# A change to a kernel

A Trainium2 kernel in raw Bass. Each change is traced through the code before it is run; then its result is given, and at the end why.

## The inputs

The reference program's inputs, by name, type and shape:

~~~text
r_dense_features: float32 [512, 128]
ids: int32 [512, 26]
tbl_0: float32 [1000, 128]
tbl_1: float32 [12500, 128]
tbl_2: float32 [1250, 128]
tbl_3: float32 [1000, 128]
tbl_4: float32 [1000, 128]
tbl_5: float32 [1000, 128]
tbl_6: float32 [125000, 128]
tbl_7: float32 [1000, 128]
tbl_8: float32 [1250, 128]
tbl_9: float32 [12500, 128]
tbl_10: float32 [1250, 128]
tbl_11: float32 [1000, 128]
tbl_12: float32 [12500, 128]
tbl_13: float32 [12500, 128]
tbl_14: float32 [12500, 128]
tbl_15: float32 [1000, 128]
tbl_16: float32 [12500, 128]
tbl_17: float32 [1000, 128]
tbl_18: float32 [1000, 128]
tbl_19: float32 [1000, 128]
tbl_20: float32 [12500, 128]
tbl_21: float32 [1000, 128]
tbl_22: float32 [1250, 128]
tbl_23: float32 [1250, 128]
tbl_24: float32 [1250, 128]
tbl_25: float32 [1250, 128]
W_top1: float32 [607, 512]
b_top1: float32 [512]
W_top2: float32 [512, 256]
b_top2: float32 [256]
W_top3: float32 [256, 1]
~~~

## The kernel

This version passes the check below.

~~~python
from contextlib import ExitStack
import concourse.bass as bass
from concourse import mybir
BATCH = 512
FEATURES = 26
DIM = 128
TILE = 128
TILES = BATCH // TILE
HIDDEN1 = 512
HIDDEN2 = 256
SLOT_PITCH = 32
ONEHOT_TABLES = [0, 3, 4, 5, 7]
ONEHOT_ROWS = 1000
SLOTS = FEATURES + 1
GATHERED_TABLES = [f for f in range(FEATURES) if f not in ONEHOT_TABLES]
N_ONEHOT = len(ONEHOT_TABLES)
N_GATHERED = len(GATHERED_TABLES)
DENSE_SLOT = N_ONEHOT
FIRST_GATHERED_SLOT = N_ONEHOT + 1
SLOT_FEATURE = ONEHOT_TABLES + [FEATURES] + GATHERED_TABLES
COLUMNS = SLOTS - 1
PAIR_CHUNKS = -(-COLUMNS // 4)
USED_CHUNKS = [2, 4, 5, 6]
def place_of(f, k):
    if k < 8:
        return 32 * (2 + k // 4) + 8 * (k % 4) + f, PAIR_CHUNKS - 1
    if 12 <= k < 16:
        return 32 * (k % 4) + 16 + f, 2
    return 32 * (k % 4) + f, k // 4
def dlrm_tower(nc, gather_ids, onehot_ids, row_numbers, tables, dense_t, w_pairs, w_dense_a, w_dense_b,
               b1, w2, b2, w3, identity, out):
    F32, I32 = mybir.dt.float32, mybir.dt.int32
    BF16 = mybir.dt.bfloat16
    ALU, ACT = mybir.AluOpType, mybir.ActivationFunctionType
    ROW_CHUNKS = -(-ONEHOT_ROWS // 128)
    LAST_ROWS = ONEHOT_ROWS - 128 * (ROW_CHUNKS - 1)
    PARTS = 3
    BATCH_T = 4
    BATCHES = -(-N_GATHERED // BATCH_T)
    BATCH_SIZE = [min(BATCH_T, N_GATHERED - BATCH_T * b) for b in range(BATCHES)]
    GROUP = 4
    PHASE = 8
    PHASES = TILE // GROUP // PHASE
    CHUNKS1 = HIDDEN1 // 128
    CHUNKS2 = HIDDEN2 // 128
    ctx = ExitStack()
    with ctx:
        def sb(name, shape, dt=F32):
            return ctx.enter_context(nc.sbuf_tensor(name, shape, dt))
        def pb(name, shape):
            return ctx.enter_context(nc.psum_tensor(name, shape, F32))
        def sem(name):
            return ctx.enter_context(nc.semaphore(name))
        gather_idx = sb("gather_idx", [128, TILES, N_GATHERED], I32)
        rows = sb("rows", [128, 2, N_GATHERED, DIM])
        embT = sb("embT", [128, BATCH, SLOT_PITCH])
        pairs = sb("pairs", [128, 2, PAIR_CHUNKS, TILE])
        ident = sb("ident", [128, 128])
        ids_i = sb("ids_i", [128, N_ONEHOT, BATCH], I32)
        row_no = sb("row_no", [128, ROW_CHUNKS])
        table = sb("table", [128, 2, ROW_CHUNKS, DIM])
        rest = sb("rest", [128, 2, ROW_CHUNKS, DIM])
        part = sb("part", [128, 2, PARTS, ROW_CHUNKS, DIM], BF16)
        onehot = sb("onehot", [128, 2, ROW_CHUNKS, BATCH], BF16)
        denseT = sb("denseT", [128, BATCH])
        wp = sb("wp", [128, len(USED_CHUNKS), HIDDEN1])
        wda = sb("wda", [128, HIDDEN1])
        wdb = sb("wdb", [128, HIDDEN1])
        w2s = sb("w2s", [128, CHUNKS1, HIDDEN2])
        w3s = sb("w3s", [128, CHUNKS2])
        b1s = sb("b1s", [128, CHUNKS1])
        b2s = sb("b2s", [128, CHUNKS2])
        h1 = sb("h1", [128, CHUNKS1, TILE])
        h2 = sb("h2", [128, CHUNKS2, TILE])
        y = sb("y", [1, BATCH])
        turned = [pb(f"turned{i}", [128, BATCH_T, TILE]) for i in range(2)]
        dots = [pb(f"dots{i}", [128, PHASE, 128]) for i in range(2)]
        mlp = [pb(f"mlp{i}", [128, 512]) for i in range(2)]
        selected = [dots[i][:, 0:4, :].rearrange("p a b -> p (a b)") for i in range(2)]
        gather_ids_loaded = sem("gather_ids_loaded")
        ident_loaded = sem("ident_loaded")
        row_no_loaded = sem("row_no_loaded")
        onehot_ids_loaded = [sem(f"onehot_ids_loaded{i}") for i in range(N_ONEHOT)]
        table_loaded = [sem(f"table_loaded{i}") for i in range(2)]
        mlp_loaded = sem("mlp_loaded")
        dense_loaded = sem("dense_loaded")
        gathered = [[sem(f"gathered{i}_{b}") for b in range(BATCHES)] for i in range(2)]
        pad_zeroed = sem("pad_zeroed")
        high_ready = sem("high_ready")
        rest_ready = sem("rest_ready")
        mid_ready = sem("mid_ready")
        low_ready = sem("low_ready")
        onehot_ready = sem("onehot_ready")
        table_selected = sem("table_selected")
        table_placed = [sem("table_placed_act"), sem("table_placed_dve")]
        slots_ready = sem("slots_ready")
        weights_added = sem("weights_added")
        transposed = sem("transposed")
        batch_placed = [sem("batch_placed_act"), sem("batch_placed_dve")]
        dots_done = sem("dots_done")
        dots_copied = [sem("dots_copied_act"), sem("dots_copied_dve")]
        folded = sem("folded")
        layer1_done = sem("layer1_done")
        h1_ready = [sem("h1_ready_act"), sem("h1_ready_dve")]
        layer2_done = sem("layer2_done")
        h2_ready = [sem("h2_ready_act"), sem("h2_ready_dve")]
        layer3_done = sem("layer3_done")
        y_ready = sem("y_ready")
        stored = sem("stored")
        PROLOGUE = []
        for i in range(max(N_ONEHOT, BATCHES)):
            if i < N_ONEHOT:
                PROLOGUE.append(("table", 0, i))
            if i < BATCHES:
                PROLOGUE.append(("batch", 0, i))
        STEADY = []
        for t in range(1, TILES):
            p = t - 1
            STEADY += [("dots", p, 0), ("dots", p, 1), ("batch", t, 0), ("dots", p, 2), ("dots", p, 3),
                       ("batch", t, 1), ("layer1", p, 0), ("batch", t, 2), ("layer2", p, 0),
                       ("batch", t, 3), ("layer3", p, 0), ("batch", t, 4), ("batch", t, 5)]
        t = TILES - 1
        EPILOGUE = [("dots", t, i) for i in range(PHASES)] + [("layer1", t, 0), ("layer2", t, 0), ("layer3", t, 0)]
        STEPS = PROLOGUE + STEADY + EPILOGUE
        def batch_no(t, b):
            return t * BATCHES + b
        def placed_by(engine, n):
            return (n + 1 - engine) // 2
        block = ctx.enter_context(nc.Block())
        @block.sync
        def _(sp):
            sp.dma_start(gather_idx[:, :, :], gather_ids).then_inc(gather_ids_loaded, 16)
            full = 128 * (ROW_CHUNKS - 1)
            for i in range(N_ONEHOT):
                if i >= 2:
                    sp.wait_ge(rest_ready, i - 1)
                sp.dma_start(table[:, i % 2, 0:ROW_CHUNKS - 1, :],
                             tables[ONEHOT_TABLES[i]][0:full, :].rearrange("(c p) d -> p c d", p=128)
                             ).then_inc(table_loaded[i % 2], 16)
                if i == 0:
                    sp.wait_ge(pad_zeroed, 1)
                sp.dma_start(table[0:LAST_ROWS, i % 2, ROW_CHUNKS - 1, :],
                             tables[ONEHOT_TABLES[i]][full:ONEHOT_ROWS, :]).then_inc(table_loaded[i % 2], 16)
                if i == 0:
                    sp.dma_start(row_no[:, :], row_numbers).then_inc(row_no_loaded, 16)
                sp.dma_start(ids_i[:, i, :], onehot_ids[i:i + 1, :].broadcast_to([128, BATCH])
                             ).then_inc(onehot_ids_loaded[i], 16)
                if i == 0:
                    sp.dma_start(ident[:, :], identity).then_inc(ident_loaded, 16)
                if i == 1:
                    sp.dma_start(denseT[:, :], dense_t).then_inc(dense_loaded, 16)
            for dst, src in ((wp[:, :, :], w_pairs), (wda[:, :], w_dense_a), (wdb[:, :], w_dense_b),
                             (b1s[:, :], b1), (w2s[:, :, :], w2), (b2s[:, :], b2), (w3s[:, :], w3)):
                sp.dma_start(dst, src).then_inc(mlp_loaded, 16)
            for t in range(TILES):
                for engine in range(2):
                    sp.wait_ge(dots_copied[engine], (t + 1) * PHASES)
                p = pairs[:, t % 2, :, :]
                for k in range(8):
                    to = 32 * (2 + k // 4) + 8 * (k % 4)
                    sp.dma_start(p[to:to + 8, PAIR_CHUNKS - 1, :],
                                 p[32 * (k % 4):32 * (k % 4) + 8, k // 4, :]).then_inc(folded, 16)
                for r in range(4):
                    sp.dma_start(p[32 * r + 16:32 * r + 32, 2, :],
                                 p[32 * r:32 * r + 16, 3, :]).then_inc(folded, 16)
            sp.wait_ge(y_ready, TILES)
            sp.dma_start(out, y[0:1, :]).then_inc(stored, 16)
            sp.wait_ge(stored, 16)
        FOLDS = 12
        MLP_LOADED = 7 * 16
        @block.gpsimd
        def _(pool):
            nc.gpsimd.memset(embT[:, :, SLOTS:SLOT_PITCH], 0.0).then_inc(slots_ready, 1)
            pool.wait_ge(gather_ids_loaded, 16)
            for t in range(TILES):
                for n in range(N_GATHERED):
                    b = n // BATCH_T
                    if t >= 2 and n % BATCH_T == 0:
                        pool.wait_ge(transposed, batch_no(t - 2, b) + 1)
                    pool.indirect_dma_start(
                        out=rows[:, t % 2, n, :], out_offset=None, in_=tables[GATHERED_TABLES[n]][:, :],
                        in_offset=bass.IndirectOffsetOnAxis(ap=gather_idx[:, t, n:n + 1], axis=0),
                    ).then_inc(gathered[t % 2][b], 16)
        def place_table(eng, copy, engine, i):
            eng.wait_ge(table_selected, i + 1)
            copy(embT[:, :, i], selected[i % 2][:, :]).then_inc(table_placed[engine], 1)
        def place_batch(eng, copy, engine, t, b):
            eng.wait_ge(transposed, batch_no(t, b) + 1)
            n, s = BATCH_SIZE[b], FIRST_GATHERED_SLOT + BATCH_T * b
            bank = turned[batch_no(t, b) % 2]
            copy(embT[:, t * TILE:(t + 1) * TILE, s:s + n].rearrange("p b s -> p s b"),
                 bank[:, 0:n, :]).then_inc(batch_placed[engine], 1)
        def copy_dots(eng, copy, engine, t, phase):
            n = t * PHASES + phase
            eng.wait_ge(dots_done, n + 1)
            if t >= 2 and phase == 0:
                eng.wait_ge(layer1_done, t - 1)
            for j in (2 * engine, 2 * engine + 1):
                block_of_j = dots[n % 2][32 * j:32 * j + 32, :, COLUMNS * j:COLUMNS * (j + 1)]
                for r in range(4):
                    c = -(-(COLUMNS - r) // 4)
                    s0 = phase * PHASE * GROUP + j
                    last = copy(
                        pairs[32 * r:32 * r + 32, t % 2, 0:c, s0:s0 + (PHASE - 1) * GROUP + 1:GROUP]
                        .rearrange("p c g -> p g c"),
                        block_of_j[:, :, r::4])
            last.then_inc(dots_copied[engine], 1)
        @block.scalar
        def _(act):
            def copy(dst, src):
                return nc.scalar.copy(dst, src)
            def split_high(i):
                act.wait_ge(table_loaded[i % 2], 32 * (i // 2 + 1))
                if i >= 2:
                    act.wait_ge(table_selected, i - 1)
                nc.scalar.copy(part[:, i % 2, 0, :, :], table[:, i % 2, :, :]).then_inc(high_ready, 1)
            def split_mid(i):
                act.wait_ge(rest_ready, i + 1)
                nc.scalar.copy(part[:, i % 2, 1, :, :], rest[:, i % 2, :, :]).then_inc(mid_ready, 1)
            def step(kind, t, i):
                if kind == "table" and i % 2 == 0:
                    place_table(act, copy, 0, i)
                elif kind == "batch" and batch_no(t, i) % 2 == 0:
                    place_batch(act, copy, 0, t, i)
                elif kind == "dots":
                    copy_dots(act, copy, 0, t, i)
                elif kind == "layer1":
                    if t == 0:
                        act.wait_ge(mlp_loaded, MLP_LOADED)
                    act.wait_ge(layer1_done, t + 1)
                    for m in range(2):
                        last = nc.scalar.activation(h1[:, m, :], mlp[0][:, m * TILE:(m + 1) * TILE], ACT.Relu,
                                                    bias=b1s[:, m:m + 1])
                    last.then_inc(h1_ready[0], 1)
                elif kind == "layer2":
                    act.wait_ge(layer2_done, t + 1)
                    nc.scalar.activation(h2[:, 0, :], mlp[0][:, 0:TILE], ACT.Relu,
                                         bias=b2s[:, 0:1]).then_inc(h2_ready[0], 1)
            split_high(0)
            done = 0
            for i in range(N_ONEHOT):
                if i + 1 < N_ONEHOT:
                    split_high(i + 1)
                split_mid(i)
                if i:
                    step(*PROLOGUE[done])
                    step(*PROLOGUE[done + 1])
                    done += 2
            for s in STEPS[done:]:
                step(*s)
        @block.vector
        def _(dve):
            def copy(dst, src):
                return nc.vector.tensor_copy(dst, src)
            def split_and_onehot(i):
                if i >= 2:
                    dve.wait_ge(table_selected, i - 1)
                dve.wait_ge(onehot_ids_loaded[i], 16)
                for c in range(ROW_CHUNKS):
                    last = nc.vector.tensor_scalar(onehot[:, i % 2, c, :], ids_i[:, i, :], row_no[:, c:c + 1],
                                                   None, ALU.is_equal)
                last.then_inc(onehot_ready, 1)
                dve.wait_ge(high_ready, i + 1)
                nc.vector.tensor_tensor(rest[:, i % 2, :, :], table[:, i % 2, :, :], part[:, i % 2, 0, :, :],
                                        ALU.subtract).then_inc(rest_ready, 1)
                dve.wait_ge(mid_ready, i + 1)
                nc.vector.tensor_tensor(part[:, i % 2, 2, :, :], rest[:, i % 2, :, :], part[:, i % 2, 1, :, :],
                                        ALU.subtract).then_inc(low_ready, 1)
            def step(kind, t, i):
                if kind == "table" and i % 2 == 1:
                    place_table(dve, copy, 1, i)
                elif kind == "batch" and batch_no(t, i) % 2 == 1:
                    place_batch(dve, copy, 1, t, i)
                elif kind == "dots":
                    copy_dots(dve, copy, 1, t, i)
                elif kind == "layer1":
                    dve.wait_ge(layer1_done, t + 1)
                    if t == 0:
                        dve.wait_ge(mlp_loaded, MLP_LOADED)
                    for m in range(2, 4):
                        last = nc.vector.tensor_scalar(h1[:, m, :], mlp[1][:, (m - 2) * TILE:(m - 1) * TILE],
                                                       b1s[:, m:m + 1], 0.0, ALU.add, ALU.max)
                    last.then_inc(h1_ready[1], 1)
                elif kind == "layer2":
                    dve.wait_ge(layer2_done, t + 1)
                    nc.vector.tensor_scalar(h2[:, 1, :], mlp[1][:, 0:TILE], b2s[:, 1:2], 0.0,
                                            ALU.add, ALU.max).then_inc(h2_ready[1], 1)
                elif kind == "layer3":
                    dve.wait_ge(layer3_done, t + 1)
                    nc.vector.tensor_copy(y[0:1, t * TILE:(t + 1) * TILE], mlp[0][0:1, 256:256 + TILE]
                                          ).then_inc(y_ready, 1)
            nc.vector.memset(table[:, :, ROW_CHUNKS - 1, :], 0.0).then_inc(pad_zeroed, 1)
            dve.wait_ge(row_no_loaded, 16)
            split_and_onehot(0)
            dve.wait_ge(dense_loaded, 16)
            nc.vector.tensor_copy(embT[:, :, DENSE_SLOT], denseT[:, :]).then_inc(slots_ready, 1)
            done = 0
            for i in range(1, N_ONEHOT):
                split_and_onehot(i)
                step(*PROLOGUE[done])
                step(*PROLOGUE[done + 1])
                done += 2
            dve.wait_ge(mlp_loaded, MLP_LOADED)
            nc.vector.tensor_tensor(wda[:, :], wda[:, :], wdb[:, :], ALU.add).then_inc(weights_added, 1)
            for s in STEPS[done:]:
                step(*s)
        @block.tensor
        def _(pe):
            def step(kind, t, i):
                if kind == "table":
                    pe.wait_ge(onehot_ready, i + 1)
                    if i >= 2:
                        pe.wait_ge(table_placed[i % 2], i // 2)
                    n = ROW_CHUNKS * PARTS
                    for m in range(n):
                        q, c = divmod(m, ROW_CHUNKS)
                        if c == 0:
                            pe.wait_ge((high_ready, mid_ready, low_ready)[q], i + 1)
                        last = nc.tensor.matmul(selected[i % 2][:, :], part[:, i % 2, q, c, :],
                                                onehot[:, i % 2, c, :], start=(m == 0), stop=(m == n - 1))
                    last.then_inc(table_selected, 1)
                elif kind == "batch":
                    n = batch_no(t, i)
                    if n == 0:
                        pe.wait_ge(ident_loaded, 16)
                    pe.wait_ge(gathered[t % 2][i], 16 * BATCH_SIZE[i] * (t // 2 + 1))
                    if n >= 2:
                        pe.wait_ge(batch_placed[n % 2], n // 2)
                    for m in range(BATCH_SIZE[i]):
                        last = nc.tensor.transpose(turned[n % 2][:, m, :], rows[:, t % 2, BATCH_T * i + m, :],
                                                   ident[:, :])
                    last.then_inc(transposed, 1)
                elif kind == "dots":
                    n = t * PHASES + i
                    if i == 0:
                        for engine in range(2):
                            pe.wait_ge(batch_placed[engine], placed_by(engine, batch_no(t + 1, 0)))
                            pe.wait_ge(table_placed[engine], placed_by(engine, N_ONEHOT))
                        pe.wait_ge(slots_ready, 2)
                    if n >= 2:
                        for engine in range(2):
                            pe.wait_ge(dots_copied[engine], n - 1)
                    for g in range(PHASE):
                        s = t * TILE + (i * PHASE + g) * GROUP
                        last = nc.tensor.matmul(dots[n % 2][:, g, 0:GROUP * COLUMNS], embT[:, s:s + GROUP, :],
                                                embT[:, s:s + GROUP, 1:SLOTS], start=True, stop=True)
                    last.then_inc(dots_done, 1)
                elif kind == "layer1":
                    if t == 0:
                        pe.wait_ge(mlp_loaded, MLP_LOADED)
                        pe.wait_ge(weights_added, 1)
                    if t >= 1:
                        pe.wait_ge(y_ready, t)
                    for m in range(CHUNKS1):
                        dst = mlp[m // 2][:, (m % 2) * TILE:(m % 2 + 1) * TILE]
                        cols = slice(128 * m, 128 * (m + 1))
                        nc.tensor.matmul(dst, wda[:, cols], denseT[:, t * TILE:(t + 1) * TILE],
                                         start=True, stop=False)
                        if m == 0:
                            for engine in range(2):
                                pe.wait_ge(dots_copied[engine], (t + 1) * PHASES)
                            pe.wait_ge(folded, (t + 1) * FOLDS * 16)
                        for u, c in enumerate(USED_CHUNKS):
                            last = nc.tensor.matmul(dst, wp[:, u, cols], pairs[:, t % 2, c, :],
                                                    start=False, stop=(c == USED_CHUNKS[-1]))
                    last.then_inc(layer1_done, 1)
                elif kind == "layer2":
                    for engine in range(2):
                        pe.wait_ge(h1_ready[engine], t + 1)
                    for m in range(CHUNKS2):
                        for c in range(CHUNKS1):
                            last = nc.tensor.matmul(mlp[m][:, 0:TILE], w2s[:, c, 128 * m:128 * (m + 1)],
                                                    h1[:, c, :], start=(c == 0), stop=(c == CHUNKS1 - 1))
                    last.then_inc(layer2_done, 1)
                elif kind == "layer3":
                    for engine in range(2):
                        pe.wait_ge(h2_ready[engine], t + 1)
                    for c in range(CHUNKS2):
                        last = nc.tensor.matmul(mlp[0][0:1, 256:256 + TILE], w3s[:, c:c + 1], h2[:, c, :],
                                                start=(c == 0), stop=(c == CHUNKS2 - 1))
                    last.then_inc(layer3_done, 1)
            for s in STEPS:
                step(*s)
def pair_row(a, b):
    a, b = min(a, b), max(a, b)
    if b == FEATURES:
        return DIM + a
    return DIM + FEATURES + a * (2 * FEATURES - a - 1) // 2 + b - a - 1
def kernel(**inputs):
    import numpy as np
    import concourse.bacc as bacc
    from concourse.bass_utils import run_bass_kernel_spmd
    ids = np.asarray(inputs["ids"])
    w1 = np.asarray(inputs["W_top1"])
    place = np.full((128, len(USED_CHUNKS)), w1.shape[0])
    for k in range(COLUMNS):
        for f in range(k + 1):
            partition, chunk = place_of(f, k)
            place[partition, USED_CHUNKS.index(chunk)] = pair_row(SLOT_FEATURE[f], SLOT_FEATURE[k + 1])
    padded = np.concatenate([w1, np.zeros((1, HIDDEN1), w1.dtype)])
    arrays = {
        "gather_ids": ids[:, GATHERED_TABLES].reshape(TILES, TILE, N_GATHERED).transpose(1, 0, 2),
        "onehot_ids": ids[:, ONEHOT_TABLES].T,
        "row_numbers": np.arange(128)[:, None].astype(np.float32) + 128 * np.arange(-(-ONEHOT_ROWS // 128), dtype=np.float32),
        "dense_t": np.asarray(inputs["r_dense_features"]).T,
        "w_pairs": padded[place],
        "w_dense_a": w1[0:DIM],
        "w_dense_b": w1[w1.shape[0] - DIM:],
        "b1": np.asarray(inputs["b_top1"]).reshape(-1, 128).T,
        "w2": np.asarray(inputs["W_top2"]).reshape(-1, 128, HIDDEN2).transpose(1, 0, 2),
        "b2": np.asarray(inputs["b_top2"]).reshape(-1, 128).T,
        "w3": np.asarray(inputs["W_top3"]).reshape(-1, 128).T,
        "identity": np.eye(128, dtype=np.float32),
    }
    arrays |= {f"tbl_{f}": np.asarray(inputs[f"tbl_{f}"]) for f in range(FEATURES)}
    arrays = {n: np.ascontiguousarray(a) for n, a in arrays.items()}
    nc = bacc.Bacc("TRN2", target_bir_lowering=False, num_devices=1)
    aps = {n: nc.dram_tensor(n, a.shape, mybir.dt.from_np(a.dtype), kind="ExternalInput").ap()
           for n, a in arrays.items()}
    out = nc.dram_tensor("out", (1, BATCH), mybir.dt.float32, kind="ExternalOutput").ap()
    dlrm_tower(nc, aps["gather_ids"], aps["onehot_ids"], aps["row_numbers"],
               [aps[f"tbl_{f}"] for f in range(FEATURES)], aps["dense_t"], aps["w_pairs"], aps["w_dense_a"],
               aps["w_dense_b"], aps["b1"], aps["w2"], aps["b2"], aps["w3"], aps["identity"], out)
    r = run_bass_kernel_spmd(nc, [arrays], core_ids=[0])
    return r.results[0]["out"].reshape(BATCH, 1)
~~~

## The check

Each version is built for the chip and then run in the instruction-level simulator with its race detector on. The run must end, and the outputs must be finite and agree with the reference within bounds. A version can fail by a data race, a semaphore race, a deadlock, NaN or inf, wrong values, a read of memory that it has not written, or a refusal by the build. The simulator fills memory that was never written with NaN and refuses most reads of bytes that still belong to an earlier tile.

## Change 1, to the kernel above

~~~diff
--- before.py
+++ after.py
@@ -30,7 +30,7 @@
 def dlrm_tower(nc, gather_ids, onehot_ids, row_numbers, tables, dense_t, w_pairs, w_dense_a, w_dense_b,
                b1, w2, b2, w3, identity, out):
     F32, I32 = mybir.dt.float32, mybir.dt.int32
-    BF16 = mybir.dt.bfloat16
+    BF16, F16 = mybir.dt.bfloat16, mybir.dt.float16
     ALU, ACT = mybir.AluOpType, mybir.ActivationFunctionType
     ROW_CHUNKS = -(-ONEHOT_ROWS // 128)
     LAST_ROWS = ONEHOT_ROWS - 128 * (ROW_CHUNKS - 1)
@@ -39,8 +39,13 @@
     BATCHES = -(-N_GATHERED // BATCH_T)
     BATCH_SIZE = [min(BATCH_T, N_GATHERED - BATCH_T * b) for b in range(BATCHES)]
     GROUP = 4
-    PHASE = 8
-    PHASES = TILE // GROUP // PHASE
+    GROUPS = TILE // GROUP
+    EARLY = 16
+    DOTS = [(t, 0, COLUMNS, g, 8, 128) for t in range(TILES - 1) for g in range(0, GROUPS, 8)]
+    DOTS += [(TILES - 1, 0, EARLY, g, 16, 64) for g in range(0, GROUPS, 16)]
+    DOTS += [(TILES - 1, EARLY, COLUMNS, g, 16, 64) for g in range(0, GROUPS, 16)]
+    EARLY_BATCHES = -(-(EARLY + 1 - FIRST_GATHERED_SLOT) // BATCH_T)
+    EARLY_SLOTS = FIRST_GATHERED_SLOT + BATCH_T * EARLY_BATCHES
     CHUNKS1 = HIDDEN1 // 128
     CHUNKS2 = HIDDEN2 // 128
     ctx = ExitStack()
@@ -57,6 +62,7 @@
         pairs = sb("pairs", [128, 2, PAIR_CHUNKS, TILE])
         ident = sb("ident", [128, 128])
         ids_i = sb("ids_i", [128, N_ONEHOT, BATCH], I32)
+        ids_h = sb("ids_h", [128, N_ONEHOT, BATCH], F16)
         row_no = sb("row_no", [128, ROW_CHUNKS])
         table = sb("table", [128, 2, ROW_CHUNKS, DIM])
         rest = sb("rest", [128, 2, ROW_CHUNKS, DIM])
@@ -74,9 +80,9 @@
         h2 = sb("h2", [128, CHUNKS2, TILE])
         y = sb("y", [1, BATCH])
         turned = [pb(f"turned{i}", [128, BATCH_T, TILE]) for i in range(2)]
-        dots = [pb(f"dots{i}", [128, PHASE, 128]) for i in range(2)]
+        dots = [pb(f"dots{i}", [128, 1024]) for i in range(2)]
         mlp = [pb(f"mlp{i}", [128, 512]) for i in range(2)]
-        selected = [dots[i][:, 0:4, :].rearrange("p a b -> p (a b)") for i in range(2)]
+        selected = [dots[i][:, 0:512] for i in range(2)]
         gather_ids_loaded = sem("gather_ids_loaded")
         ident_loaded = sem("ident_loaded")
         row_no_loaded = sem("row_no_loaded")
@@ -86,6 +92,7 @@
         dense_loaded = sem("dense_loaded")
         gathered = [[sem(f"gathered{i}_{b}") for b in range(BATCHES)] for i in range(2)]
         pad_zeroed = sem("pad_zeroed")
+        ids_half = sem("ids_half")
         high_ready = sem("high_ready")
         rest_ready = sem("rest_ready")
         mid_ready = sem("mid_ready")
@@ -113,15 +120,20 @@
                 PROLOGUE.append(("table", 0, i))
             if i < BATCHES:
                 PROLOGUE.append(("batch", 0, i))
-        STEADY = []
-        for t in range(1, TILES):
-            p = t - 1
-            STEADY += [("dots", p, 0), ("dots", p, 1), ("batch", t, 0), ("dots", p, 2), ("dots", p, 3),
-                       ("batch", t, 1), ("layer1", p, 0), ("batch", t, 2), ("layer2", p, 0),
-                       ("batch", t, 3), ("layer3", p, 0), ("batch", t, 4), ("batch", t, 5)]
-        t = TILES - 1
-        EPILOGUE = [("dots", t, i) for i in range(PHASES)] + [("layer1", t, 0), ("layer2", t, 0), ("layer3", t, 0)]
-        STEPS = PROLOGUE + STEADY + EPILOGUE
+        def steps(text):
+            names = {"D": "dots", "B": "batch", "P": "layer1_dense", "L": "layer1", "M": "layer2", "Y": "layer3"}
+            return [(names[w[0]], *map(int, w[1:].split("."))) for w in text.split()]
+        STEPS = PROLOGUE + steps("""
+            D0.0 B1.0 D0.1 B1.1 D0.2 B1.2 D0.3 B1.3 B1.4 B1.5
+            D1.0 D1.1 P0.0 L0.0 B2.0 D1.2 M0.0 D1.3 B2.1 Y0.0 B2.2 B2.3 P1.0 L1.0 B2.4 M1.0 B2.5 Y1.0
+            D2.0 D2.1 B3.0 D2.2 D2.3 B3.1 B3.2 D3.0 D3.1 B3.3 P2.0 L2.0 B3.4 M2.0 P3.0 Y2.0 B3.5
+            D3.2 D3.3 L3.0 M3.0 Y3.0""")
+        def dots_no(t, i):
+            return [n for n, d in enumerate(DOTS) if d[0] == t][i]
+        def folds_after(t):
+            return max(n for n, d in enumerate(DOTS) if d[0] == t and d[1] < EARLY) + 1
+        def dots_after(t):
+            return max(n for n, d in enumerate(DOTS) if d[0] == t) + 1
         def batch_no(t, b):
             return t * BATCHES + b
         def placed_by(engine, n):
@@ -131,7 +143,13 @@
         def _(sp):
             sp.dma_start(gather_idx[:, :, :], gather_ids).then_inc(gather_ids_loaded, 16)
             full = 128 * (ROW_CHUNKS - 1)
+            sp.dma_start(ids_i[:, 0, :], onehot_ids[0:1, :].broadcast_to([128, BATCH])
+                         ).then_inc(onehot_ids_loaded[0], 16)
+            sp.dma_start(row_no[:, :], row_numbers).then_inc(row_no_loaded, 16)
             for i in range(N_ONEHOT):
+                if i >= 1:
+                    sp.dma_start(ids_i[:, i, :], onehot_ids[i:i + 1, :].broadcast_to([128, BATCH])
+                                 ).then_inc(onehot_ids_loaded[i], 16)
                 if i >= 2:
                     sp.wait_ge(rest_ready, i - 1)
                 sp.dma_start(table[:, i % 2, 0:ROW_CHUNKS - 1, :],
@@ -142,10 +160,6 @@
                 sp.dma_start(table[0:LAST_ROWS, i % 2, ROW_CHUNKS - 1, :],
                              tables[ONEHOT_TABLES[i]][full:ONEHOT_ROWS, :]).then_inc(table_loaded[i % 2], 16)
                 if i == 0:
-                    sp.dma_start(row_no[:, :], row_numbers).then_inc(row_no_loaded, 16)
-                sp.dma_start(ids_i[:, i, :], onehot_ids[i:i + 1, :].broadcast_to([128, BATCH])
-                             ).then_inc(onehot_ids_loaded[i], 16)
-                if i == 0:
                     sp.dma_start(ident[:, :], identity).then_inc(ident_loaded, 16)
                 if i == 1:
                     sp.dma_start(denseT[:, :], dense_t).then_inc(dense_loaded, 16)
@@ -154,7 +168,7 @@
                 sp.dma_start(dst, src).then_inc(mlp_loaded, 16)
             for t in range(TILES):
                 for engine in range(2):
-                    sp.wait_ge(dots_copied[engine], (t + 1) * PHASES)
+                    sp.wait_ge(dots_copied[engine], folds_after(t))
                 p = pairs[:, t % 2, :, :]
                 for k in range(8):
                     to = 32 * (2 + k // 4) + 8 * (k % 4)
@@ -190,18 +204,20 @@
             bank = turned[batch_no(t, b) % 2]
             copy(embT[:, t * TILE:(t + 1) * TILE, s:s + n].rearrange("p b s -> p s b"),
                  bank[:, 0:n, :]).then_inc(batch_placed[engine], 1)
-        def copy_dots(eng, copy, engine, t, phase):
-            n = t * PHASES + phase
+        def copy_dots(eng, copy, engine, t, i):
+            n = dots_no(t, i)
+            _, k0, k1, g0, groups, pitch = DOTS[n]
             eng.wait_ge(dots_done, n + 1)
-            if t >= 2 and phase == 0:
+            if t >= 2 and i == 0:
                 eng.wait_ge(layer1_done, t - 1)
+            bank = dots[n % 2][:, 0:groups * pitch].rearrange("p (g x) -> p g x", x=pitch)
             for j in (2 * engine, 2 * engine + 1):
-                block_of_j = dots[n % 2][32 * j:32 * j + 32, :, COLUMNS * j:COLUMNS * (j + 1)]
+                block_of_j = bank[32 * j:32 * j + 32, :, (k1 - k0) * j:(k1 - k0) * (j + 1)]
                 for r in range(4):
-                    c = -(-(COLUMNS - r) // 4)
-                    s0 = phase * PHASE * GROUP + j
+                    c0, c1 = k0 // 4, -(-(k1 - r) // 4)
+                    s0 = g0 * GROUP + j
                     last = copy(
-                        pairs[32 * r:32 * r + 32, t % 2, 0:c, s0:s0 + (PHASE - 1) * GROUP + 1:GROUP]
+                        pairs[32 * r:32 * r + 32, t % 2, c0:c1, s0:s0 + (groups - 1) * GROUP + 1:GROUP]
                         .rearrange("p c g -> p g c"),
                         block_of_j[:, :, r::4])
             last.then_inc(dots_copied[engine], 1)
@@ -209,6 +225,9 @@
         def _(act):
             def copy(dst, src):
                 return nc.scalar.copy(dst, src)
+            def halve_ids(i):
+                act.wait_ge(onehot_ids_loaded[i], 16)
+                nc.scalar.copy(ids_h[:, i, :], ids_i[:, i, :]).then_inc(ids_half, 1)
             def split_high(i):
                 act.wait_ge(table_loaded[i % 2], 32 * (i // 2 + 1))
                 if i >= 2:
@@ -236,10 +255,12 @@
                     act.wait_ge(layer2_done, t + 1)
                     nc.scalar.activation(h2[:, 0, :], mlp[0][:, 0:TILE], ACT.Relu,
                                          bias=b2s[:, 0:1]).then_inc(h2_ready[0], 1)
+            halve_ids(0)
             split_high(0)
             done = 0
             for i in range(N_ONEHOT):
                 if i + 1 < N_ONEHOT:
+                    halve_ids(i + 1)
                     split_high(i + 1)
                 split_mid(i)
                 if i:
@@ -255,9 +276,9 @@
             def split_and_onehot(i):
                 if i >= 2:
                     dve.wait_ge(table_selected, i - 1)
-                dve.wait_ge(onehot_ids_loaded[i], 16)
+                dve.wait_ge(ids_half, i + 1)
                 for c in range(ROW_CHUNKS):
-                    last = nc.vector.tensor_scalar(onehot[:, i % 2, c, :], ids_i[:, i, :], row_no[:, c:c + 1],
+                    last = nc.vector.tensor_scalar(onehot[:, i % 2, c, :], ids_h[:, i, :], row_no[:, c:c + 1],
                                                    None, ALU.is_equal)
                 last.then_inc(onehot_ready, 1)
                 dve.wait_ge(high_ready, i + 1)
@@ -300,12 +321,17 @@
                 step(*PROLOGUE[done])
                 step(*PROLOGUE[done + 1])
                 done += 2
+            nc.vector.memset(embT[:, (TILES - 1) * TILE:, EARLY_SLOTS:SLOTS], 0.0).then_inc(slots_ready, 1)
             dve.wait_ge(mlp_loaded, MLP_LOADED)
             nc.vector.tensor_tensor(wda[:, :], wda[:, :], wdb[:, :], ALU.add).then_inc(weights_added, 1)
             for s in STEPS[done:]:
                 step(*s)
         @block.tensor
         def _(pe):
+            def cols(m):
+                return slice(128 * m, 128 * (m + 1))
+            def hidden(m):
+                return mlp[m // 2][:, (m % 2) * TILE:(m % 2 + 1) * TILE]
             def step(kind, t, i):
                 if kind == "table":
                     pe.wait_ge(onehot_ready, i + 1)
@@ -331,38 +357,47 @@
                                                    ident[:, :])
                     last.then_inc(transposed, 1)
                 elif kind == "dots":
-                    n = t * PHASES + i
-                    if i == 0:
+                    n = dots_no(t, i)
+                    _, k0, k1, g0, groups, pitch = DOTS[n]
+                    batches = EARLY_BATCHES if k1 == EARLY else BATCHES
+                    for engine in range(2):
+                        pe.wait_ge(batch_placed[engine], placed_by(engine, batch_no(t, batches)))
+                    if n == 0:
                         for engine in range(2):
-                            pe.wait_ge(batch_placed[engine], placed_by(engine, batch_no(t + 1, 0)))
                             pe.wait_ge(table_placed[engine], placed_by(engine, N_ONEHOT))
-                        pe.wait_ge(slots_ready, 2)
+                        pe.wait_ge(slots_ready, 3)
                     if n >= 2:
                         for engine in range(2):
                             pe.wait_ge(dots_copied[engine], n - 1)
-                    for g in range(PHASE):
-                        s = t * TILE + (i * PHASE + g) * GROUP
-                        last = nc.tensor.matmul(dots[n % 2][:, g, 0:GROUP * COLUMNS], embT[:, s:s + GROUP, :],
-                                                embT[:, s:s + GROUP, 1:SLOTS], start=True, stop=True)
+                    width = GROUP * (k1 - k0)
+                    for g in range(groups):
+                        s = t * TILE + (g0 + g) * GROUP
+                        last = nc.tensor.matmul(dots[n % 2][:, g * pitch:g * pitch + width],
+                                                embT[:, s:s + GROUP, :], embT[:, s:s + GROUP, 1 + k0:1 + k1],
+                                                start=True, stop=True)
                     last.then_inc(dots_done, 1)
-                elif kind == "layer1":
+                elif kind == "layer1_dense":
                     if t == 0:
                         pe.wait_ge(mlp_loaded, MLP_LOADED)
                         pe.wait_ge(weights_added, 1)
                     if t >= 1:
                         pe.wait_ge(y_ready, t)
                     for m in range(CHUNKS1):
-                        dst = mlp[m // 2][:, (m % 2) * TILE:(m % 2 + 1) * TILE]
-                        cols = slice(128 * m, 128 * (m + 1))
-                        nc.tensor.matmul(dst, wda[:, cols], denseT[:, t * TILE:(t + 1) * TILE],
-                                         start=True, stop=False)
-                        if m == 0:
-                            for engine in range(2):
-                                pe.wait_ge(dots_copied[engine], (t + 1) * PHASES)
-                            pe.wait_ge(folded, (t + 1) * FOLDS * 16)
+                        nc.tensor.matmul(hidden(m), wda[:, cols(m)], denseT[:, t * TILE:(t + 1) * TILE],
+                                         start=(m % 2 == 0), stop=False, skip_group_check=True)
+                    pe.wait_ge(folded, (t + 1) * FOLDS * 16)
+                    for m in range(CHUNKS1):
+                        nc.tensor.matmul(hidden(m), wp[:, 0, cols(m)], pairs[:, t % 2, USED_CHUNKS[0], :],
+                                         start=False, stop=False, skip_group_check=True)
+                elif kind == "layer1":
+                    for engine in range(2):
+                        pe.wait_ge(dots_copied[engine], dots_after(t))
+                    for m in range(CHUNKS1):
                         for u, c in enumerate(USED_CHUNKS):
-                            last = nc.tensor.matmul(dst, wp[:, u, cols], pairs[:, t % 2, c, :],
-                                                    start=False, stop=(c == USED_CHUNKS[-1]))
+                            if u:
+                                last = nc.tensor.matmul(hidden(m), wp[:, u, cols(m)], pairs[:, t % 2, c, :],
+                                                        start=False, stop=(c == USED_CHUNKS[-1]),
+                                                        skip_group_check=True)
                     last.then_inc(layer1_done, 1)
                 elif kind == "layer2":
                     for engine in range(2):
~~~

### Trace

1. The diff, hunk by hunk.
 - Constants: `F16`; a `DOTS` table replaces PHASE/PHASES; `EARLY`, `EARLY_BATCHES`, `EARLY_SLOTS` are new.
 - Buffers: `ids_h` in fp16 (5 KiB' per partition); `dots` becomes [128, 1024]; `selected` is its first 512 columns.
 - Semaphore `ids_half`.
 - `STEPS` is rewritten as text, with a new kind `layer1_dense` (P); `dots_no`, `folds_after`, `dots_after` are new.
 - SP: ids and row_no loads move earlier; the fold wait becomes `folds_after(t)`.
 - `copy_dots` takes column and group ranges.
 - ACT: `halve_ids`. DVE: reads `ids_h`; a new memset of embT.
 - PE: dots by table; layer1 split in two, with new start flags.

2. Numbers. COLUMNS = 26, FIRST_GATHERED_SLOT = 6, N_GATHERED = 21, BATCHES = 6. EARLY_BATCHES = ceil((17-6)/4) = 3, EARLY_SLOTS = 18. DOTS holds 0..11 for tiles 0..2, 12 and 13 for the early columns of tile 3, 14 and 15 for the late ones. `folds_after` gives 4, 8, 12, 14; `dots_after` gives 4, 8, 12, 16. `ids_h` is 5·512·2 = 5120 bytes per partition; the growth is small.

3. Is the fp16 compare exact? Ids run below 1000 and fp16 holds integers to 2048, while the Trainium skill says the Vector engine computes in fp32 after conversion. `halve_ids(i)` increments `ids_half` in order on ACT, and DVE waits `i + 1` before its first read. `row_no` is still guarded by `dve.wait_ge(row_no_loaded, 16)`. Closed.

4. Does the new memset clash with placements? It writes samples 384..511, slots 18..26, on DVE. ACT later places batch 22 into slots 22..25. The chain is memset, `slots_ready` 3 (pad, dense, memset), PE wait at n == 0, transposes of B3.4, `transposed`, ACT wait. `pe.wait_ge(slots_ready, 3)` is the line that orders it.

5. D3.0 and D3.1 read all 32 slots of tile 3 as stationary operand: are any unwritten? Batches 18..20 are awaited: `placed_by(0, 21)` = 11, `placed_by(1, 21)` = 10. Slots 18..26 are zeros from the memset and 27..31 from the Pool memset. The B3.3 placement must not overwrite slots under the read; it waits on a transpose that PE issues after D3.1, and matmuls complete in order according to the Trainium skill's TensorE page. Closed.

6. PSUM shapes. Pitch 128 with width 104, and pitch 64 with width 64 or 40: 512 is a multiple of either pitch, so no matmul crosses a 2 KiB bank. Copy shapes: early, c0 = 0, c1 = 4 for every r, against 16 columns taken `r::4`, giving 4. Late, r = 0: chunks 4..6, columns 0, 4, 8, three each; r = 2: chunks 4..5, columns 2 and 6, two each. Shapes agree.

7. Folding tile 3 after only its early columns: folds read chunks 0, 1, 3, all written by DOTS 12 and 13, and write chunk 2 partitions in the upper halves and chunk 6 partitions 64..127. The late copies write chunk 6 only at r = 0, 1, so partitions 0..63. No overlap.

8. Accumulation in `layer1_dense`: m = 0 starts bank mlp[0] and clears its bits; m = 1 has start False and finds its bits clear, so it overwrites. The Trainium skill's PSUM page describes that idiom with disjoint columns. m = 2, 3 likewise on mlp[1]. Values hold.

9. The `folded` counts. P waits `(t + 1) * FOLDS * 16`: 192, 384, 576, 768. For P0, folds of tile 1 need dots_copied 8, so D1.3, which PE issues after P0; closed. For P1, D2.0 comes later; closed. For P2, the order is `D3.0 D3.1 B3.3 P2.0`: folds of tile 3 need 14 copies, which D3.1 supplies before P2's wait. SP does not wait for tile 2's folds to land, so increments of tile 3 could help to reach 576. That is an open, schedule-dependent semaphore hazard on the printed lines.

10. Another wait in `layer1_dense`: `if t >= 1: pe.wait_ge(y_ready, t)`. Who raises it? DVE in "layer3", after `dve.wait_ge(layer3_done, t + 1)`; PE raises `layer3_done` in its own Y step. P1.0: needs 1; Y0.0 stands before it in the text. P2.0: needs 2; Y1.0 stands before it at the end of the second row. P3.0: needs 3. The row reads `P2.0 L2.0 B3.4 M2.0 P3.0 Y2.0 B3.5`, so Y2.0 is after P3.0.

11. Could y_ready reach 3 another way? Its only increment is the one `tensor_copy` into `y` per tile. Before P3.0, PE has issued Y0.0 and Y1.0 only, so `layer3_done` is 2 and DVE has raised `y_ready` to 2 at most. The third increment needs `layer3_done` 3, from Y2.0, which sits behind the blocked wait on the same PE stream. PE stops at P3.0; DVE, in its own list, skips P3.0 (no branch for that kind) and stops at Y2.0 for layer3_done 3; SP stops at `sp.wait_ge(y_ready, TILES)`. This is a cycle on every schedule.

12. Do earlier steps get as far as that? Prologue, tile 0 and tile 1 waits refer to earlier steps in all lists: L0.0 needs 4 copies of D0.0..D0.3, M0.0 needs h1 from L0.0, D2.0's copy needs layer1_done 1. Nothing blocks sooner.

13. Weighing: step 9's hazard is met earlier in program order, but depends on timing and on the detector's treatment of late increments. Step 11's cycle is certain. The forecast is a hang, PE at P3.0 waiting for `y_ready` 3, with the semaphore race as the second candidate.

Verdict before the run: it deadlocks (chance of passing: 2 in 100).

### Result

The version failed with a semaphore race.

~~~text
SemaphoreRace: SP (I-126) increments semaphore 142:folded from 576 to 592 and is not ordered after PE (I-1454)'s wait for it >= 576, which can be met by SP (I-112) (incremented it to 400), SP (I-113) (incremented it to 416), SP (I-114) (incremented it to 432), SP (I-115) (incremented it to 448), SP (I-116) (incremented it to 464), SP (I-117) (incremented it to 480), SP (I-118) (incremented it to 496), SP (I-119) (incremented it to 512), SP (I-120) (incremented it to 528), SP (I-121) (incremented it to 544), SP (I-122) (incremented it to 560), SP (I-123) (incremented it to 576) and also by SP (I-113) (incremented it to 416), SP (I-114) (incremented it to 432), SP (I-115) (incremented it to 448), SP (I-116) (incremented it to 464), SP (I-117) (incremented it to 480), SP (I-118) (incremented it to 496), SP (I-119) (incremented it to 512), SP (I-120) (incremented it to 528), SP (I-121) (incr
~~~

## Trying a fix

Step 9 holds: PE I-1454 waits in P2.0 for `folded` 576, and SP I-126 is tile 3's first fold, 576 to 592. The message is cut. SP must wait for earlier folds to land. Steps 10 and 11 hold too, so Y2.0 must precede P3.0.

~~~diff
--- before.py
+++ after.py
@@ -127,5 +127,5 @@
             D0.0 B1.0 D0.1 B1.1 D0.2 B1.2 D0.3 B1.3 B1.4 B1.5
             D1.0 D1.1 P0.0 L0.0 B2.0 D1.2 M0.0 D1.3 B2.1 Y0.0 B2.2 B2.3 P1.0 L1.0 B2.4 M1.0 B2.5 Y1.0
-            D2.0 D2.1 B3.0 D2.2 D2.3 B3.1 B3.2 D3.0 D3.1 B3.3 P2.0 L2.0 B3.4 M2.0 P3.0 Y2.0 B3.5
+            D2.0 D2.1 B3.0 D2.2 D2.3 B3.1 B3.2 D3.0 D3.1 B3.3 P2.0 L2.0 B3.4 M2.0 Y2.0 P3.0 B3.5
             D3.2 D3.3 L3.0 M3.0 Y3.0""")
         def dots_no(t, i):
@@ -139,4 +139,5 @@
         def placed_by(engine, n):
             return (n + 1 - engine) // 2
+        FOLDS = 12
         block = ctx.enter_context(nc.Block())
         @block.sync
@@ -170,4 +171,6 @@
                 for engine in range(2):
                     sp.wait_ge(dots_copied[engine], folds_after(t))
+                if t >= 1:
+                    sp.wait_ge(folded, t * FOLDS * 16)
                 p = pairs[:, t % 2, :, :]
                 for k in range(8):
@@ -181,5 +184,4 @@
             sp.dma_start(out, y[0:1, :]).then_inc(stored, 16)
             sp.wait_ge(stored, 16)
-        FOLDS = 12
         MLP_LOADED = 7 * 16
         @block.gpsimd
~~~

SP now waits for 192, 384 and 576 before the folds of tiles 1, 2 and 3, so each later increment follows every increment that PE's wait counts. `FOLDS` is defined before the SP block uses it. With Y2.0 first, `y_ready` can reach 3, and layer 3's start no longer clears bits under tile 3's sums. The remaining risk is a fault hidden behind the first, perhaps in the new memset or the shared accumulation banks; both looked ordered. Chance of passing: 87 in 100.

The patched version passed the check.

The run confirms that the two mends together pass the check; no run tested either alone, and the patched version was not run on a chip. The wait on `folded` cures the race with real order. It gives up overlap: no fold of one tile is issued before the folds of the tile before have landed. The swap of `Y2.0` and `P3.0` puts tile 3's dense part one step later in the PE list. Moving `FOLDS = 12` changes no order.

## Why change 1 failed

For a wait for at least a count, an increment that the wait did not count is safe when it is ordered after the wait, or after the increments that the wait counted. It races when it is ordered after neither and the wait can also be met with it in place of an increment that the wait counted. In the first kernel the folds of tile t+1 needed all dots copies of that tile, and its dots followed layer1 of t on PE, so they came after the wait.

The hang has its own rule: a wait on PE cannot end when the increment that it lacks needs a later step of the same PE list. Before the change, layer3 of each tile stood before layer1 of the next.

A chip could be harmed by the race too (not run): the Trainium skill's DMA page says that early engine completions of a later DMA can fill the count of an earlier one, and reports stale data seen that way. Here tile 2's folded rows of `pairs` could be read stale.

The trace in hindsight. Step 9 found the right pair and number, then left it as "an open, schedule-dependent semaphore hazard". Step 13 ranked it below the hang because it "depends on timing and on the detector's treatment of late increments". What was not checked is that the rule concerns missing order, not the moment of arrival. `D3.0 D3.1 B3.3 P2.0` shows no order after the wait, and SP had no wait that ordered tile 3's folds after tile 2's. P2.0 also precedes P3.0 on PE, so the race could be reported before the hang.

Step 8's "Values hold" is false for tile 3 in the printed order: `Y2.0` stands between `P3.0` and `L3.0`, and its `start=(c == 0)` matmul writes partition 0 of `mlp[0]`, so it would clear the bits of that bank's first quadrant and `L3.0` would overwrite partial sums there. The hang stands before that point, and the swap removes both.

Steps 10 and 11 hold on the code. The failing run stopped at the race, so the hang was not run. The patched version lacks it: its list reads `Y2.0 P3.0`.

To carry over. When a reordering lets later increments of a shared cumulative semaphore, such as the next tile's DMA folds, start before an earlier wait on it, check that each later increment is ordered after that wait or after the increments that it counts. Rank a missing order that is met earlier on the queue above a later deadlock.
